# A change to a kernel

A Trainium2 kernel in Tile for eight cores. Each change is traced through the code before it is run; then its result is given, and at the end why.

## The inputs

From the reference program:

~~~python
kernel_name = 'mk_flamingo_gated_d1_seqx_r4_2bcc33'
~~~

The reference program's inputs, by name, type and shape, before any split over the cores:

~~~text
x: bfloat16 [8, 256, 512]
ctx_2048: bfloat16 [8, 256, 512]
mask_Bx1x2048_fk1: bfloat16 [8, 1, 512]
g_xattn: bfloat16 [1]
g_ffn: bfloat16 [1]
L0_xattn_Wq: bfloat16 [256, 256]
L0_xattn_bq: bfloat16 [256]
L0_xattn_Wk: bfloat16 [256, 256]
L0_xattn_bk: bfloat16 [256]
L0_xattn_Wv: bfloat16 [256, 256]
L0_xattn_bv: bfloat16 [256]
L0_ffn_Wr: bfloat16 [32, 512]
L0_ffn_U: bfloat16 [32, 512, 16]
L0_ffn_V: bfloat16 [32, 16, 512]
L0_ffn_attr: bfloat16 [32, 32]
L0_ffn_Wa: bfloat16 [1, 32]
~~~

## The kernel

This version passes the check below.

~~~python
from concourse import bass, mybir
from concourse.libnrt import PhysicalAddress
from concourse.masks import make_identity
from concourse.replica_groups import get_dma_mask_from_physical
import concourse.tile as tile
F32 = mybir.dt.float32
BF16 = mybir.dt.bfloat16
ALU = mybir.AluOpType
ACTF = mybir.ActivationFunctionType
ET = mybir.EngineType
AX = mybir.AxisListType
R8 = ("core_a", "core_b", "hbm")
T = 512
EPS = 1e-5
def input_shard_spec():
    return {
        "x": (R8, None, None),
        "ctx_2048": (R8, None, None),
        "mask_Bx1x2048_fk1": (R8, None, None),
    }
def logical_to_phys(logical, node):
    for k in range(128):
        pa = PhysicalAddress.from_phys(k, node_id=node)
        if pa.to_logical() == logical:
            return pa
    raise AssertionError(logical)
def kernel(tc: tile.TileContext, ins: dict, outs: list) -> None:
    nc = tc.nc
    x_d, c_d, m_d = ins["x"], ins["ctx_2048"], ins["mask_Bx1x2048_fk1"]
    out = outs[0]
    V, G, S, P = nc.vector, nc.gpsimd, nc.scalar, nc.tensor
    FG = [(0, 64), (64, 128), (192, 64)]
    with (
        tc.sbuf_pool(name="const", bufs=1) as cp,
        tc.sbuf_pool(name="work", bufs=2) as wp,
        tc.sbuf_pool(name="epool", bufs=6) as ep,
        tc.psum_pool(name="ps_s", bufs=3) as ps_s,
        tc.psum_pool(name="ps_acc", bufs=1) as ps_acc,
        tc.psum_pool(name="ps_w", bufs=1) as ps_w,
    ):
        x_sb = cp.tile([128, 2, T], BF16, name="x_sb")
        ctx_sb = cp.tile([128, 2, T], BF16, name="ctx_sb")
        w_sb = cp.tile([128, 3, 2, 256], BF16, name="w_sb")
        nc.sync.dma_start(out=x_sb[:, 0], in_=x_d[0, 0:128, :])
        S.dma_start(out=x_sb[:, 1], in_=x_d[0, 128:256, :])
        S.dma_start(out=w_sb[:, 0], in_=ins["L0_xattn_Wk"].rearrange("(a p) c -> p a c", p=128))
        nc.sync.dma_start(out=ctx_sb[:], in_=c_d[0].rearrange("(a p) t -> p a t", p=128))
        S.dma_start(out=w_sb[:, 1], in_=ins["L0_xattn_Wq"].rearrange("(a p) c -> p a c", p=128))
        S.preload_act_table_set("natural_log_exp_and_others")
        nc.sync.dma_start(out=w_sb[:, 2], in_=ins["L0_xattn_Wv"].rearrange("(a p) c -> p a c", p=128))
        ident = cp.tile([128, 128], BF16, name="ident")
        ones = cp.tile([128, 128], BF16, name="ones")
        zeros = cp.tile([128, 512], BF16, name="zeros")
        bpad = cp.tile([1, 2, 16, 32], BF16, name="bpad")
        wT = cp.tile([128, 2, 2, 16, 32], BF16, name="wT")
        V.memset(ones[:], 1.0)
        G.affine_select(ident[:], ones[:], [[-1, 128]], ALU.is_equal, 0.0, base=0, channel_multiplier=1)
        V.memset(bpad[:], 0.0)
        G.memset(zeros[:], 0.0)
        V.memset(bpad[:, 0, :, 16:17], 1.0)
        V.memset(bpad[:, 1, :, 17:18], 999424.0)
        V.memset(wT[:], 0.0)
        eps_t = cp.tile([128, 1], F32, name="eps_t")
        V.memset(eps_t[:], EPS)
        mhalf = cp.tile([128, 1], F32, name="mhalf")
        V.memset(mhalf[:], -0.5)
        bvb = cp.tile([128, 256], BF16, name="bvb")
        msk = cp.tile([128, 4], BF16, name="msk")
        gg = cp.tile([128, 2], BF16, name="gg")
        for bi, nm in enumerate(("L0_xattn_bk", "L0_xattn_bq")):
            G.dma_start(out=bpad[:, bi, :, 0:16], in_=ins[nm].rearrange("(o h d) -> o h d", o=1, d=16))
        G.dma_start(out=msk[:], in_=m_d[0, 0].rearrange("(p c) -> p c", c=4))
        G.dma_start(out=bvb[:], in_=ins["L0_xattn_bv"].rearrange("(o c) -> o c", o=1).broadcast_to([128, 256]))
        G.dma_start(out=gg[:, 0:1], in_=ins["g_xattn"].rearrange("(o c) -> o c", o=1).broadcast_to([128, 1]))
        G.dma_start(out=gg[:, 1:2], in_=ins["g_ffn"].rearrange("(o c) -> o c", o=1).broadcast_to([128, 1]))
        wr_sb = cp.tile([32, T], BF16, name="wr_sb")
        nc.sync.dma_start(out=wr_sb[:], in_=ins["L0_ffn_Wr"][:, :])
        attr_sb = cp.tile([32, 32], BF16, name="attr_sb")
        nc.sync.dma_start(out=attr_sb[:], in_=ins["L0_ffn_attr"][:, :])
        wa_sb = cp.tile([32, 1], BF16, name="wa_sb")
        nc.sync.dma_start(out=wa_sb[:], in_=ins["L0_ffn_Wa"].rearrange("o a -> a o"))
        u_sb = cp.tile([128, 32, 64], BF16, name="u_sb")
        nc.sync.dma_start(out=u_sb[:], in_=ins["L0_ffn_U"].rearrange("s (p c) r -> p s (c r)", c=4))
        v_sb = cp.tile([128, 4, T], BF16, name="v_sb")
        for qq in range(4):
            nc.sync.dma_start(
                out=v_sb[32 * qq : 32 * qq + 32],
                in_=ins["L0_ffn_V"].rearrange("s (m q) h -> q s m h", q=4)[qq],
            )
        xg = []
        for g, (lo, n) in enumerate(FG):
            xt = cp.tile([n, T], BF16, name=f"xg{g}")
            nc.sync.dma_start(out=xt[:], in_=x_d[0, lo : lo + n, :])
            xg.append(xt)
        st = cp.tile([128, 2, V.BN_STATS_DIM], F32, name="st")
        mv = cp.tile([128, 2, 2], F32, name="mv")
        xn = cp.tile([128, 2, T], BF16, name="xn")
        rstd = cp.tile([128, 2], F32, name="rstd")
        wvT = cp.tile([128, 2, 256], BF16, name="wvT")
        bias = cp.tile([128, 8], F32, name="bias")
        kT = cp.tile([128, 4, T], BF16, name="kT")
        qT = cp.tile([128, 4, T], BF16, name="qT")
        vaug = cp.tile([128, 4, 16, 17], BF16, name="vaug")
        def w_half(wi, o, pool, tag, eng):
            pt = pool.tile([128, 2, 128], BF16, name="pt", tag=tag)
            for a in range(2):
                P.transpose(pt[:, a], w_sb[:, wi, o, a * 128 : (a + 1) * 128], ident[:])
            eng(wT[:, wi, :, 8 * o : 8 * o + 8, 0:16], pt[:].rearrange("p a (h d) -> p a h d", d=16))
        def project(i, which, pool, tag, act=False):
            src = ctx_sb if which == 0 else xn
            dst = kT if which == 0 else qT
            pp = pool.tile([128, T], F32, name="pp", tag=tag)
            for a in range(2):
                P.matmul(
                    pp[:],
                    wT[:, which, a].rearrange("p h d -> p (h d)")[:, i * 128 : (i + 1) * 128],
                    src[:, a],
                    start=a == 0,
                    stop=a == 1,
                )
            o = dst[:, i].rearrange("k (c p) -> k c p", c=4)
            r = pp[:].rearrange("k (p c) -> k c p", c=4)
            b = bias[:, 4 * which + i : 4 * which + i + 1]
            if act == "split":
                S.activation(o[:, 0:2], r[:, 0:2], ACTF.Identity, bias=b)
                V.tensor_scalar(o[:, 2:4], r[:, 2:4], b, None, ALU.add)
            elif act:
                S.activation(o, r, ACTF.Identity, bias=b)
            else:
                V.tensor_scalar(o, r, b, None, ALU.add)
        def v_weights(pool, tag):
            pt = pool.tile([128, 2, 256], BF16, name="ptv", tag=tag)
            for a in range(2):
                for o in range(2):
                    P.transpose(pt[:, a, o * 128 : (o + 1) * 128], w_sb[:, 2, o, a * 128 : (a + 1) * 128], ident[:])
            V.tensor_copy(wvT[:], pt[:])
        bvm = cp.tile([128, 4, 256], BF16, name="bvm")
        def project_v():
            pp = ps_s.tile([128, 4, 256], F32, name="ppv", tag="sp")
            for c in range(4):
                for a in range(2):
                    P.matmul(
                        pp[:, c],
                        ctx_sb[:, a].rearrange("k (p c) -> k c p", c=4)[:, c],
                        wvT[:, a],
                        start=a == 0,
                        stop=a == 1,
                    )
            return pp
        def evac_v(pp):
            for c in range(4):
                V.scalar_tensor_tensor(
                    vaug[:, c, :, 0:16],
                    pp[:, c].rearrange("p (h d) -> p h d", d=16),
                    msk[:, c : c + 1],
                    bvm[:, c].rearrange("p (h d) -> p h d", d=16),
                    ALU.mult,
                    ALU.add,
                )
        tg = cp.tile([128, 2], F32, name="tg")
        tmg = cp.tile([128, 4], F32, name="tmg")
        def gates():
            S.activation(tg[:], gg[:], ACTF.Exp, scale=2.0)
            V.tensor_scalar(tg[:], tg[:], 1.0, None, ALU.add)
            V.reciprocal(tg[:], tg[:])
            V.tensor_scalar(tg[:], tg[:], -2.0, 1.0, ALU.mult, ALU.add)
            V.tensor_scalar(tmg[:], msk[:], tg[:, 0:1], None, ALU.mult)
        xc = cp.tile([128, 2, T], BF16, name="xc")
        xcT = cp.tile([128, 4, 256], BF16, name="xcT")
        wrT = cp.tile([128, 4, 33], BF16, name="wrT")
        uc = cp.tile([128, 4, T], BF16, name="uc")
        aw = cp.tile([128, 32], F32, name="aw")
        us = cp.tile([128, T], F32, name="us")
        usb = cp.tile([128, T], BF16, name="usb")
        def prep_x():
            for a in range(2):
                V.tensor_scalar(xc[:, a], x_sb[:, a], mv[:, a, 0:1], None, ALU.subtract)
            pt = ps_w.tile([128, 2, 4, 128], BF16, name="ptx", tag="w")
            for a in range(2):
                for c in range(4):
                    P.transpose(pt[:, a, c], xc[:, a].rearrange("k (p c) -> k c p", c=4)[:, c], ident[:])
            for a in range(2):
                V.tensor_copy(xcT[:, :, a * 128 : (a + 1) * 128], pt[:, a])
        def prep_router():
            wm = cp.tile([32, 1], F32, name="wm")
            wrc = cp.tile([32, T], BF16, name="wrc")
            V.tensor_reduce(wm[:], wr_sb[:], AX.X, ALU.add)
            V.tensor_scalar(wm[:], wm[:], 1.0 / T, None, ALU.mult)
            V.tensor_scalar(wrc[:], wr_sb[:], wm[:], None, ALU.subtract)
            pt = ps_w.tile([128, 5, 32], BF16, name="ptr", tag="w")
            for c in range(4):
                P.transpose(pt[:, c], wrc[:].rearrange("k (p c) -> k c p", c=4)[:, c], ident[0:32, 0:32])
            P.transpose(pt[0:32, 4], attr_sb[:], ident[0:32, 0:32])
            V.tensor_copy(wrT[:, :, 0:32], pt[:, 0:4])
            V.memset(wrT[:, :, 32:33], 1.0)
            atT = cp.tile([32, 32], BF16, name="atT")
            V.tensor_copy(atT[:], pt[0:32, 4])
            war = cp.tile([32, 128], BF16, name="war")
            V.tensor_copy(war[:], wa_sb[:].broadcast_to([32, 128]))
            pz = ps_w.tile([128, 32], F32, name="pz", tag="w")
            P.matmul(pz[:], war[:], atT[:], start=True, stop=True)
            S.activation(aw[:], pz[:], ACTF.Exp, scale=-1.0)
            V.tensor_scalar(aw[:], aw[:], 1.0, None, ALU.add)
            V.reciprocal(aw[:], aw[:])
        def prep_u():
            pu = ps_w.tile([128, T], F32, name="pu", tag="w")
            for c in range(4):
                P.matmul(
                    pu[:], ones[:, 0:128], u_sb[:, :, c * 16 : (c + 1) * 16], start=c == 0, stop=c == 3
                )
            um = cp.tile([128, T], F32, name="um")
            V.tensor_scalar(um[:], pu[:], 1.0 / T, None, ALU.mult)
            for c in range(4):
                G.tensor_tensor(
                    uc[:, c].rearrange("p (r s) -> p s r", r=16),
                    u_sb[:, :, c * 16 : (c + 1) * 16],
                    um[:].rearrange("p (s r) -> p s r", r=16),
                    ALU.subtract,
                )
        at_t = [cp.tile([128, 4, n], BF16, name=f"at{g}") for g, (lo, n) in enumerate(FG)]
        x2_t = [cp.tile([128, 4, n], BF16, name=f"x2_{g}") for g, (lo, n) in enumerate(FG)]
        sq_t = [cp.tile([128, 4, n], BF16, name=f"sq{g}") for g, (lo, n) in enumerate(FG)]
        GRP = [(0, 0), (1, 0), (1, 64), (2, 0)]
        lands = [cp.tile([n, 8, T], BF16, name=f"land{g}") for g, (lo, n) in enumerate(FG)]
        with tc.collective(
            replica_groups=[list(range(8))], shared_outs=[l[:] for l in lands], sems=3
        ) as cc:
            es = {}
            accs = {}
            def burst(n):
                i, c = divmod(n, 4)
                for pair in range(2):
                    sp = ps_s.tile([128, 2, T], F32, name="sp", tag="sp")
                    for jj in range(2):
                        j = pair * 2 + jj
                        P.matmul(
                            sp[:, jj],
                            kT[32 * j : 32 * j + 32, i, c * 128 : (c + 1) * 128],
                            qT[32 * j : 32 * j + 32, i, :],
                            start=True,
                            stop=True,
                        )
                    e = ep.tile([128, 2, T], BF16, name="e")
                    S.activation(e[:], sp[:], ACTF.Exp, scale=0.25)
                    es[n, pair] = e
            def pv(n, pair):
                i, c = divmod(n, 4)
                first = c == 0 and pair == 0
                if first:
                    accs[i] = ps_acc.tile([128, T], F32, name="acc", tag="acc")
                av = accs[i][:, 0:272].rearrange("p (c h e) -> p c h e", c=4, h=4)
                e = es.pop((n, pair))
                for jj in range(2):
                    j = pair * 2 + jj
                    for tcn in range(4):
                        P.matmul(
                            av[:, tcn, j],
                            e[:, jj, tcn * 128 : (tcn + 1) * 128],
                            vaug[:, c, 4 * i + j],
                            start=first and jj == 0 and tcn == 0,
                            stop=pair == 1 and c == 3 and jj == 1 and tcn == 3,
                            skip_group_check=True,
                        )
            def normalise(i, last):
                g, off = GRP[i]
                av = accs[i][:, 0:272].rearrange("p (c h e) -> p c h e", c=4, h=4)
                at, x2, sq = (t[:, :, off : off + 64] for t in (at_t[g], x2_t[g], sq_t[g]))
                r = wp.tile([128, 4, 4], F32, name="r")
                V.tensor_scalar(r[:], av[:, :, :, 16], 1e-36, None, ALU.max)
                V.reciprocal(r[:], r[:])
                V.tensor_tensor(r[:], r[:], tmg[:].unsqueeze(2).broadcast_to([128, 4, 4]), ALU.mult)
                V.tensor_tensor(
                    at.rearrange("p c (h d) -> p c h d", d=16),
                    av[:, :, :, 0:16],
                    r[:].unsqueeze(3).broadcast_to([128, 4, 4, 16]),
                    ALU.mult,
                )
                E = V if last else G
                E.tensor_tensor(x2, at, xcT[:, :, 64 * i : 64 * i + 64], ALU.add)
                E.tensor_tensor(sq, x2, x2, ALU.mult)
            def ffn(g):
                lo, n = FG[g]
                last = g == 2
                at, x2, sq = at_t[g], x2_t[g], sq_t[g]
                def bank(shape, nm):
                    if last:
                        return ps_s.tile(shape, F32, name=nm, tag="sp")
                    return ps_w.tile(shape, F32, name=nm, tag="w")
                sc = bank([n, 40], "sc")
                for c in range(4):
                    P.matmul(sc[:, 0:33], x2[:, c], wrT[:, c], start=c == 0, stop=c == 3)
                for c in range(4):
                    P.matmul(sc[:, 33:34], sq[:, c], ones[:, 0:1], start=c == 0, stop=c == 3)
                scs = wp.tile([n, 34], F32, name=f"scs{g}")
                V.tensor_copy(scs[:], sc[:, 0:34])
                hu = bank([128, 4, n], "hu")
                for m in range(4):
                    for c in range(4):
                        P.matmul(hu[:, m], uc[:, c, m * 128 : (m + 1) * 128], x2[:, c], start=c == 0, stop=c == 3)
                hus = wp.tile([128, 4, n], BF16, name=f"hus{g}")
                mean = wp.tile([n, 1], F32, name=f"mean{g}")
                var = wp.tile([n, 1], F32, name=f"var{g}")
                rs = wp.tile([n, 1], F32, name=f"rs{g}")
                V.tensor_scalar(mean[:], scs[:, 32:33], 1.0 / T, None, ALU.mult)
                V.tensor_tensor(var[:], mean[:], mean[:], ALU.mult)
                V.scalar_tensor_tensor(var[:], scs[:, 33:34], 1.0 / T, var[:], ALU.mult, ALU.subtract)
                if last:
                    S.activation(rs[:], var[:], ACTF.Ln, bias=eps_t[0:n])
                    S.activation(rs[:], rs[:], ACTF.Exp, scale=-0.5)
                else:
                    V.tensor_scalar(var[:], var[:], EPS, None, ALU.add)
                    G.tensor_tensor(rs[:], var[:], mhalf[0:n], ALU.pow)
                m8 = wp.tile([n, 8], F32, name=f"m8{g}")
                V.max(m8[:], scs[:, 0:32])
                d = wp.tile([n, 32], F32, name=f"d{g}")
                V.tensor_scalar(d[:], scs[:, 0:32], m8[:, 0:1], None, ALU.subtract)
                p = wp.tile([n, 32], F32, name=f"p{g}")
                z = wp.tile([n, 1], F32, name=f"z{g}")
                S.activation(p[:], d[:], ACTF.Exp, scale=rs[:], accum_out=z[:])
                V.tensor_copy(hus[:], hu[:])
                xs = wp.tile([n, T], F32, name=f"xs{g}")
                def attn_back(dst, start):
                    for c in range(4):
                        P.matmul(
                            dst[:, c * 128 : (c + 1) * 128], at[:, c], ident[:], start=start, stop=True,
                            skip_group_check=True,
                        )
                if last:
                    xa = bank([n, T], "xa")
                    attn_back(xa, True)
                    V.tensor_tensor(
                        xs[:].rearrange("k (p c) -> k c p", c=4),
                        xa[:].rearrange("k (c p) -> k c p", c=4),
                        xg[g][:].rearrange("k (p c) -> k c p", c=4),
                        ALU.add,
                    )
                yield
                mp = wp.tile([n, 4, 32], BF16, name=f"mp{g}")
                s2 = wp.tile([n, 1], F32, name=f"s2{g}")
                ga = wp.tile([n, 1], F32, name=f"ga{g}")
                junk = wp.tile([n, 32], F32, name=f"junk{g}")
                V.scalar_tensor_tensor(
                    mp[:],
                    scs[:, 0:32].unsqueeze(1).broadcast_to([n, 4, 32]),
                    m8[:, 1:2],
                    p[:].unsqueeze(1).broadcast_to([n, 4, 32]),
                    ALU.is_ge,
                    ALU.mult,
                    accum_out=s2[:],
                )
                gx = bank([128, n], "gx")
                P.matmul(gx[:], mp[:].rearrange("k q s -> k (q s)"), ident[0:n, 0:n], start=True, stop=True)
                hg = wp.tile([128, 4, n], BF16, name=f"hg{g}")
                V.tensor_tensor(hg[:], gx[:].unsqueeze(1).broadcast_to([128, 4, n]), hus[:], ALU.mult)
                V.scalar_tensor_tensor(junk[:], mp[:, 0], 4.0, aw[0:n], ALU.mult, ALU.mult, accum_out=ga[:])
                rr = wp.tile([n, 1], F32, name=f"rr{g}")
                co = wp.tile([n, 1], F32, name=f"co{g}")
                V.scalar_tensor_tensor(rr[:], z[:], 4e-8, s2[:], ALU.mult, ALU.add)
                V.reciprocal(rr[:], rr[:])
                V.tensor_tensor(co[:], ga[:], rr[:], ALU.mult)
                V.tensor_scalar(co[:], co[:], 0.8, 3.6, ALU.mult, ALU.add)
                V.tensor_tensor(co[:], co[:], rr[:], ALU.mult)
                V.tensor_tensor(co[:], co[:], rs[:], ALU.mult)
                V.tensor_tensor(co[:], co[:], tg[0:n, 1:2], ALU.mult)
                yield
                if not last:
                    xa = bank([n, T], "xa")
                    attn_back(xa, True)
                    V.tensor_tensor(
                        xs[:].rearrange("k (p c) -> k c p", c=4),
                        xa[:].rearrange("k (c p) -> k c p", c=4),
                        xg[g][:].rearrange("k (p c) -> k c p", c=4),
                        ALU.add,
                    )
                y = bank([n, T], "y")
                for m in range(4):
                    P.matmul(y[:], hg[:, m], v_sb[:, m], start=m == 0, stop=m == 3)
                yo = wp.tile([n, T], BF16, name=f"yo{g}")
                V.scalar_tensor_tensor(yo[:], y[:], co[:], xs[:], ALU.mult, ALU.add)
                send(g, yo)
            def send(g, yo):
                lo, n = FG[g]
                sem = cc.sems[g]
                for arm in tc.SwitchCoreId([ET.Pool, ET.SP], n=128):
                    base = arm.logical - arm.logical % 8
                    rank = arm.logical % 8
                    pas = [logical_to_phys(base + r, arm.node_id_4) for r in range(8)]
                    masks = [get_dma_mask_from_physical(pa.phys, pas[0].phys) for pa in pas]
                    if rank:
                        cc.remote_dma(
                            lands[g][:, rank],
                            yo[:],
                            remote_sem=sem,
                            pid=pas[0].pnc,
                            routing_id=pas[0].rid,
                            dma_engine_mask=masks[rank],
                        )
                    else:
                        if g == 0:
                            cc.wait_entry_barrier(synchronizes=[l[:] for l in lands])
                        nc.sync.dma_start(out=out[0, lo : lo + n, :], in_=yo[:])
                        cc.wait_inc(sem, sum(bin(m).count("1") for m in masks[1:]), acquire=[lands[g][:]])
                        nc.sync.dma_start(
                            out=out[1:8, lo : lo + n, :].rearrange("b t h -> t b h"), in_=lands[g][:, 1:8]
                        )
            with tc.manual_schedule(engines={ET.PE, ET.DVE, ET.Activation}):
                warm = ps_w.tile([128, T], F32, name="warm", tag="w")
                for _ in range(9):
                    P.matmul(warm[:], zeros[:, 0:128], zeros[:], start=True, stop=True)
                V.bn_stats(st[:, 0], x_sb[:, 0])
                V.bn_stats(st[:, 1], x_sb[:, 1])
                for a in range(2):
                    V.bn_aggr(mv[:, a], st[:, a : a + 1])
                S.activation(rstd[:], mv[:, :, 1], ACTF.Ln, bias=eps_t[:])
                S.activation(rstd[:], rstd[:], ACTF.Exp, scale=-0.5)
                w_half(0, 0, ps_s, "sp", S.copy)
                bps = ps_acc.tile([128, 8], F32, name="bps", tag="acc")
                for n in range(8):
                    P.matmul(
                        bps[:, n : n + 1],
                        bpad[:, n // 4].rearrange("o h d -> o (h d)")[:, (n % 4) * 128 : (n % 4 + 1) * 128],
                        ones[0:1, 0:1],
                        start=True,
                        stop=True,
                    )
                S.copy(bias[:], bps[:])
                for _ in range(2):
                    P.matmul(warm[:], zeros[:, 0:128], zeros[:], start=True, stop=True)
                w_half(1, 0, ps_s, "sp", V.tensor_copy)
                for a in range(2):
                    V.tensor_scalar(xn[:, a], x_sb[:, a], mv[:, a, 0:1], rstd[:, a : a + 1], ALU.subtract, ALU.mult)
                project(0, 0, ps_s, "sp", act=True)
                v_weights(ps_w, "w")
                project(0, 1, ps_s, "sp", act="split")
                for c in range(4):
                    G.tensor_copy(vaug[:, c, :, 16], msk[:, c : c + 1].broadcast_to([128, 16]))
                    V.tensor_scalar(bvm[:, c], bvb[:], msk[:, c : c + 1], None, ALU.mult)
                ppv = project_v()
                gates()
                burst(0)
                evac_v(ppv)
                gens = {}
                def step(g):
                    def run():
                        if g not in gens:
                            gens[g] = ffn(g)
                        next(gens[g], None)
                    return run
                def proj(i, w):
                    return lambda: project(i, w, ps_w, "w")
                fill = {
                    0: [lambda: w_half(0, 1, ps_w, "w", V.tensor_copy), lambda: w_half(1, 1, ps_w, "w", V.tensor_copy)],
                    1: [proj(1, 0)],
                    2: [proj(1, 1)],
                    3: [prep_x],
                    4: [prep_u],
                    5: [proj(2, 0)],
                    6: [proj(2, 1), prep_router],
                    7: [proj(3, 0)],
                    8: [proj(3, 1)],
                    9: [step(0)],
                    11: [step(0)],
                    12: [step(0)],
                    13: [step(1)],
                    15: [step(1)],
                }
                for n in range(16):
                    if n < 15:
                        burst(n + 1)
                    if n > 0:
                        pv(n - 1, 1)
                        if n % 4 == 0:
                            normalise(n // 4 - 1, False)
                    if n % 4 != 0:
                        pv(n, 0)
                    for f in fill.get(n, []):
                        f()
                    if n % 4 == 0:
                        pv(n, 0)
                step(1)()
                pv(15, 1)
                normalise(3, True)
                for _ in range(3):
                    step(2)()
~~~

## The check

Each version is built for the chip and then run in the instruction-level simulator with its race detector on. The run must end, and the outputs must be finite and agree with the reference within bounds. A version can fail by a data race, a semaphore race, a deadlock, NaN or inf, wrong values, a read of memory that it has not written, or a refusal by the build. The simulator fills memory that was never written with NaN and refuses most reads of bytes that still belong to an earlier tile. Tile gives a tile its slot at its first write; tiles of one tag take their slots in the order in which the code first writes them, while other ready work may be reordered; a deadlock over slots is found when the kernel is built.

## Change 1, to the kernel above

~~~diff
--- before.py
+++ after.py
@@ -29,7 +29,7 @@
     x_d, c_d, m_d = ins["x"], ins["ctx_2048"], ins["mask_Bx1x2048_fk1"]
     out = outs[0]
     V, G, S, P = nc.vector, nc.gpsimd, nc.scalar, nc.tensor
-    FG = [(0, 64), (64, 128), (192, 64)]
+    FG = [(0, 128), (128, 64), (192, 64)]
     with (
         tc.sbuf_pool(name="const", bufs=1) as cp,
         tc.sbuf_pool(name="work", bufs=2) as wp,
@@ -50,18 +50,18 @@
         nc.sync.dma_start(out=w_sb[:, 2], in_=ins["L0_xattn_Wv"].rearrange("(a p) c -> p a c", p=128))
         ident = cp.tile([128, 128], BF16, name="ident")
         ones = cp.tile([128, 128], BF16, name="ones")
-        zeros = cp.tile([128, 512], BF16, name="zeros")
         bpad = cp.tile([1, 2, 16, 32], BF16, name="bpad")
         wT = cp.tile([128, 2, 2, 16, 32], BF16, name="wT")
         V.memset(ones[:], 1.0)
         G.affine_select(ident[:], ones[:], [[-1, 128]], ALU.is_equal, 0.0, base=0, channel_multiplier=1)
         V.memset(bpad[:], 0.0)
-        G.memset(zeros[:], 0.0)
         V.memset(bpad[:, 0, :, 16:17], 1.0)
         V.memset(bpad[:, 1, :, 17:18], 999424.0)
         V.memset(wT[:], 0.0)
         eps_t = cp.tile([128, 1], F32, name="eps_t")
         V.memset(eps_t[:], EPS)
+        ones_t = cp.tile([128, 128], BF16, name="ones_t")
+        V.memset(ones_t[:], 1.0 / T)
         mhalf = cp.tile([128, 1], F32, name="mhalf")
         V.memset(mhalf[:], -0.5)
         bvb = cp.tile([128, 256], BF16, name="bvb")
@@ -118,6 +118,13 @@
                     start=a == 0,
                     stop=a == 1,
                 )
+            kq[i, which] = pp
+            if act is not None:
+                evac_kq(i, which, act)
+        kq = {}
+        def evac_kq(i, which, act):
+            pp = kq.pop((i, which))
+            dst = kT if which == 0 else qT
             o = dst[:, i].rearrange("k (c p) -> k c p", c=4)
             r = pp[:].rearrange("k (p c) -> k c p", c=4)
             b = bias[:, 4 * which + i : 4 * which + i + 1]
@@ -167,11 +174,8 @@
             V.tensor_scalar(tmg[:], msk[:], tg[:, 0:1], None, ALU.mult)
         xc = cp.tile([128, 2, T], BF16, name="xc")
         xcT = cp.tile([128, 4, 256], BF16, name="xcT")
-        wrT = cp.tile([128, 4, 33], BF16, name="wrT")
-        uc = cp.tile([128, 4, T], BF16, name="uc")
+        wrT = cp.tile([128, 4, 32], BF16, name="wrT")
         aw = cp.tile([128, 32], F32, name="aw")
-        us = cp.tile([128, T], F32, name="us")
-        usb = cp.tile([128, T], BF16, name="usb")
         def prep_x():
             for a in range(2):
                 V.tensor_scalar(xc[:, a], x_sb[:, a], mv[:, a, 0:1], None, ALU.subtract)
@@ -182,17 +186,11 @@
             for a in range(2):
                 V.tensor_copy(xcT[:, :, a * 128 : (a + 1) * 128], pt[:, a])
         def prep_router():
-            wm = cp.tile([32, 1], F32, name="wm")
-            wrc = cp.tile([32, T], BF16, name="wrc")
-            V.tensor_reduce(wm[:], wr_sb[:], AX.X, ALU.add)
-            V.tensor_scalar(wm[:], wm[:], 1.0 / T, None, ALU.mult)
-            V.tensor_scalar(wrc[:], wr_sb[:], wm[:], None, ALU.subtract)
             pt = ps_w.tile([128, 5, 32], BF16, name="ptr", tag="w")
             for c in range(4):
-                P.transpose(pt[:, c], wrc[:].rearrange("k (p c) -> k c p", c=4)[:, c], ident[0:32, 0:32])
+                P.transpose(pt[:, c], wr_sb[:].rearrange("k (p c) -> k c p", c=4)[:, c], ident[0:32, 0:32])
             P.transpose(pt[0:32, 4], attr_sb[:], ident[0:32, 0:32])
-            V.tensor_copy(wrT[:, :, 0:32], pt[:, 0:4])
-            V.memset(wrT[:, :, 32:33], 1.0)
+            V.tensor_copy(wrT[:], pt[:, 0:4])
             atT = cp.tile([32, 32], BF16, name="atT")
             V.tensor_copy(atT[:], pt[0:32, 4])
             war = cp.tile([32, 128], BF16, name="war")
@@ -202,25 +200,11 @@
             S.activation(aw[:], pz[:], ACTF.Exp, scale=-1.0)
             V.tensor_scalar(aw[:], aw[:], 1.0, None, ALU.add)
             V.reciprocal(aw[:], aw[:])
-        def prep_u():
-            pu = ps_w.tile([128, T], F32, name="pu", tag="w")
-            for c in range(4):
-                P.matmul(
-                    pu[:], ones[:, 0:128], u_sb[:, :, c * 16 : (c + 1) * 16], start=c == 0, stop=c == 3
-                )
-            um = cp.tile([128, T], F32, name="um")
-            V.tensor_scalar(um[:], pu[:], 1.0 / T, None, ALU.mult)
-            for c in range(4):
-                G.tensor_tensor(
-                    uc[:, c].rearrange("p (r s) -> p s r", r=16),
-                    u_sb[:, :, c * 16 : (c + 1) * 16],
-                    um[:].rearrange("p (s r) -> p s r", r=16),
-                    ALU.subtract,
-                )
         at_t = [cp.tile([128, 4, n], BF16, name=f"at{g}") for g, (lo, n) in enumerate(FG)]
         x2_t = [cp.tile([128, 4, n], BF16, name=f"x2_{g}") for g, (lo, n) in enumerate(FG)]
+        xz_t = [cp.tile([128, 4, n], BF16, name=f"xz{g}") for g, (lo, n) in enumerate(FG)]
         sq_t = [cp.tile([128, 4, n], BF16, name=f"sq{g}") for g, (lo, n) in enumerate(FG)]
-        GRP = [(0, 0), (1, 0), (1, 64), (2, 0)]
+        GRP = [(0, 0), (0, 64), (1, 0), (2, 0)]
         lands = [cp.tile([n, 8, T], BF16, name=f"land{g}") for g, (lo, n) in enumerate(FG)]
         with tc.collective(
             replica_groups=[list(range(8))], shared_outs=[l[:] for l in lands], sems=3
@@ -264,7 +248,7 @@
             def normalise(i, last):
                 g, off = GRP[i]
                 av = accs[i][:, 0:272].rearrange("p (c h e) -> p c h e", c=4, h=4)
-                at, x2, sq = (t[:, :, off : off + 64] for t in (at_t[g], x2_t[g], sq_t[g]))
+                at, x2 = (t[:, :, off : off + 64] for t in (at_t[g], x2_t[g]))
                 r = wp.tile([128, 4, 4], F32, name="r")
                 V.tensor_scalar(r[:], av[:, :, :, 16], 1e-36, None, ALU.max)
                 V.reciprocal(r[:], r[:])
@@ -277,106 +261,123 @@
                 )
                 E = V if last else G
                 E.tensor_tensor(x2, at, xcT[:, :, 64 * i : 64 * i + 64], ALU.add)
-                E.tensor_tensor(sq, x2, x2, ALU.mult)
             def ffn(g):
                 lo, n = FG[g]
                 last = g == 2
-                at, x2, sq = at_t[g], x2_t[g], sq_t[g]
+                at, x2, xz, sq = at_t[g], x2_t[g], xz_t[g], sq_t[g]
                 def bank(shape, nm):
                     if last:
                         return ps_s.tile(shape, F32, name=nm, tag="sp")
                     return ps_w.tile(shape, F32, name=nm, tag="w")
-                sc = bank([n, 40], "sc")
+                def attn_back(dst, start):
+                    for c in range(4):
+                        P.matmul(
+                            dst.rearrange("k (p c) -> k c p", c=4)[:, c], at[:, c], ident[:], start=start and c == 0,
+                            stop=not start and c == 3, skip_group_check=True,
+                        )
+                if last:
+                    big = bank([128, 2, T], "big")
+                    stt, hu = big[:, 0], big[:, 1, 0 : 4 * n].rearrange("k (m t) -> k m t", m=4)
+                else:
+                    stt = bank([128, T], "stt")[:]
+                mean, sc, ss = stt[:, 0:n], stt[0:n, 128:160], stt[0:n, 160:161]
                 for c in range(4):
-                    P.matmul(sc[:, 0:33], x2[:, c], wrT[:, c], start=c == 0, stop=c == 3)
+                    P.matmul(mean, ones_t[:], at[:, c], start=c == 0, stop=c == 3)
+                V.tensor_tensor(xz[:], x2[:], mean.unsqueeze(1).broadcast_to([128, 4, n]), ALU.subtract)
+                V.tensor_tensor(sq[:], xz[:], xz[:], ALU.mult)
+                if not last:
+                    yield
                 for c in range(4):
-                    P.matmul(sc[:, 33:34], sq[:, c], ones[:, 0:1], start=c == 0, stop=c == 3)
-                scs = wp.tile([n, 34], F32, name=f"scs{g}")
-                V.tensor_copy(scs[:], sc[:, 0:34])
-                hu = bank([128, 4, n], "hu")
+                    P.matmul(sc, xz[:, c], wrT[:, c], start=c == 0, stop=c == 3)
+                for c in range(4):
+                    P.matmul(ss, sq[:, c], ones_t[:, 0:1], start=c == 0, stop=c == 3)
+                if not last:
+                    scs = wp.tile([n, 33], F32, name=f"scs{g}")
+                    V.tensor_copy(scs[:], stt[0:n, 128:161])
+                    sc, ss = scs[:, 0:32], scs[:, 32:33]
+                    hu = bank([128, 4, n], "hu")[:]
                 for m in range(4):
                     for c in range(4):
-                        P.matmul(hu[:, m], uc[:, c, m * 128 : (m + 1) * 128], x2[:, c], start=c == 0, stop=c == 3)
-                hus = wp.tile([128, 4, n], BF16, name=f"hus{g}")
-                mean = wp.tile([n, 1], F32, name=f"mean{g}")
-                var = wp.tile([n, 1], F32, name=f"var{g}")
+                        P.matmul(
+                            hu[:, m],
+                            u_sb[:].rearrange("p s (c r) -> p c r s", c=4)[:, c, 4 * m : 4 * m + 4],
+                            xz[:, c],
+                            start=c == 0,
+                            stop=c == 3,
+                        )
                 rs = wp.tile([n, 1], F32, name=f"rs{g}")
-                V.tensor_scalar(mean[:], scs[:, 32:33], 1.0 / T, None, ALU.mult)
-                V.tensor_tensor(var[:], mean[:], mean[:], ALU.mult)
-                V.scalar_tensor_tensor(var[:], scs[:, 33:34], 1.0 / T, var[:], ALU.mult, ALU.subtract)
                 if last:
-                    S.activation(rs[:], var[:], ACTF.Ln, bias=eps_t[0:n])
+                    S.activation(rs[:], ss, ACTF.Ln, bias=eps_t[0:n])
                     S.activation(rs[:], rs[:], ACTF.Exp, scale=-0.5)
                 else:
-                    V.tensor_scalar(var[:], var[:], EPS, None, ALU.add)
+                    var = wp.tile([n, 1], F32, name=f"var{g}")
+                    V.tensor_scalar(var[:], ss, EPS, None, ALU.add)
                     G.tensor_tensor(rs[:], var[:], mhalf[0:n], ALU.pow)
                 m8 = wp.tile([n, 8], F32, name=f"m8{g}")
-                V.max(m8[:], scs[:, 0:32])
+                V.max(m8[:], sc)
                 d = wp.tile([n, 32], F32, name=f"d{g}")
-                V.tensor_scalar(d[:], scs[:, 0:32], m8[:, 0:1], None, ALU.subtract)
+                V.tensor_scalar(d[:], sc, m8[:, 0:1], None, ALU.subtract)
                 p = wp.tile([n, 32], F32, name=f"p{g}")
                 z = wp.tile([n, 1], F32, name=f"z{g}")
                 S.activation(p[:], d[:], ACTF.Exp, scale=rs[:], accum_out=z[:])
-                V.tensor_copy(hus[:], hu[:])
-                xs = wp.tile([n, T], F32, name=f"xs{g}")
-                def attn_back(dst, start):
-                    for c in range(4):
-                        P.matmul(
-                            dst[:, c * 128 : (c + 1) * 128], at[:, c], ident[:], start=start, stop=True,
-                            skip_group_check=True,
-                        )
+                hus = wp.tile([128, 4, n], BF16, name=f"hus{g}")
+                V.tensor_copy(hus[:], hu)
                 if last:
-                    xa = bank([n, T], "xa")
-                    attn_back(xa, True)
-                    V.tensor_tensor(
-                        xs[:].rearrange("k (p c) -> k c p", c=4),
-                        xa[:].rearrange("k (c p) -> k c p", c=4),
-                        xg[g][:].rearrange("k (p c) -> k c p", c=4),
-                        ALU.add,
-                    )
-                yield
+                    late = bank([128, 2, T], "late")
+                    gx = late[:, 0, 0:n]
+                    xa = late[0:n, 1]
+                    P.matmul(xa, ident[:, 64:128], x_sb[:, 1], start=True, stop=False, skip_group_check=True)
+                    attn_back(xa, False)
+                    xs = wp.tile([n, T], F32, name=f"xs{g}")
+                    S.copy(xs[:], xa)
+                else:
+                    yield
                 mp = wp.tile([n, 4, 32], BF16, name=f"mp{g}")
                 s2 = wp.tile([n, 1], F32, name=f"s2{g}")
                 ga = wp.tile([n, 1], F32, name=f"ga{g}")
                 junk = wp.tile([n, 32], F32, name=f"junk{g}")
+                hg = wp.tile([128, 4, n], BF16, name=f"hg{g}")
                 V.scalar_tensor_tensor(
                     mp[:],
-                    scs[:, 0:32].unsqueeze(1).broadcast_to([n, 4, 32]),
+                    sc.unsqueeze(1).broadcast_to([n, 4, 32]),
                     m8[:, 1:2],
                     p[:].unsqueeze(1).broadcast_to([n, 4, 32]),
                     ALU.is_ge,
                     ALU.mult,
                     accum_out=s2[:],
                 )
-                gx = bank([128, n], "gx")
-                P.matmul(gx[:], mp[:].rearrange("k q s -> k (q s)"), ident[0:n, 0:n], start=True, stop=True)
-                hg = wp.tile([128, 4, n], BF16, name=f"hg{g}")
-                V.tensor_tensor(hg[:], gx[:].unsqueeze(1).broadcast_to([128, 4, n]), hus[:], ALU.mult)
+                def expand(src):
+                    P.matmul(gx, src[:].rearrange("k q s -> k (q s)"), ident[0:n, 0:n], start=True, stop=True)
+                    V.tensor_tensor(hg[:], gx.unsqueeze(1).broadcast_to([128, 4, n]), hus[:], ALU.mult)
+                if last:
+                    expand(mp)
                 V.scalar_tensor_tensor(junk[:], mp[:, 0], 4.0, aw[0:n], ALU.mult, ALU.mult, accum_out=ga[:])
                 rr = wp.tile([n, 1], F32, name=f"rr{g}")
                 co = wp.tile([n, 1], F32, name=f"co{g}")
+                rt = wp.tile([n, 1], F32, name=f"rt{g}")
                 V.scalar_tensor_tensor(rr[:], z[:], 4e-8, s2[:], ALU.mult, ALU.add)
+                V.tensor_tensor(rt[:], rs[:], tg[0:n, 1:2], ALU.mult)
                 V.reciprocal(rr[:], rr[:])
-                V.tensor_tensor(co[:], ga[:], rr[:], ALU.mult)
-                V.tensor_scalar(co[:], co[:], 0.8, 3.6, ALU.mult, ALU.add)
-                V.tensor_tensor(co[:], co[:], rr[:], ALU.mult)
-                V.tensor_tensor(co[:], co[:], rs[:], ALU.mult)
-                V.tensor_tensor(co[:], co[:], tg[0:n, 1:2], ALU.mult)
-                yield
+                V.tensor_tensor(rt[:], rt[:], rr[:], ALU.mult)
+                V.scalar_tensor_tensor(co[:], ga[:], 0.8, rr[:], ALU.mult, ALU.mult)
+                V.scalar_tensor_tensor(co[:], co[:], 3.6, rt[:], ALU.add, ALU.mult)
                 if not last:
-                    xa = bank([n, T], "xa")
-                    attn_back(xa, True)
-                    V.tensor_tensor(
-                        xs[:].rearrange("k (p c) -> k c p", c=4),
-                        xa[:].rearrange("k (c p) -> k c p", c=4),
-                        xg[g][:].rearrange("k (p c) -> k c p", c=4),
-                        ALU.add,
-                    )
+                    mpc = wp.tile([n, 4, 32], BF16, name=f"mpc{g}")
+                    V.tensor_scalar(mpc[:], mp[:], co[:], None, ALU.mult)
+                    gx = bank([128, n], "gx")[:]
+                    expand(mpc)
+                    yield
                 y = bank([n, T], "y")
+                yo = wp.tile([n, T], BF16, name=f"yo{g}")
+                if not last:
+                    attn_back(y[:], True)
                 for m in range(4):
-                    P.matmul(y[:], hg[:, m], v_sb[:, m], start=m == 0, stop=m == 3)
-                yo = wp.tile([n, T], BF16, name=f"yo{g}")
-                V.scalar_tensor_tensor(yo[:], y[:], co[:], xs[:], ALU.mult, ALU.add)
+                    P.matmul(y[:], hg[:, m], v_sb[:, m], start=last and m == 0, stop=m == 3, skip_group_check=True)
+                if last:
+                    V.scalar_tensor_tensor(yo[:], y[:], co[:], xs[:], ALU.mult, ALU.add)
+                else:
+                    yield
+                    V.tensor_tensor(yo[:], y[:], xg[g][:], ALU.add)
                 send(g, yo)
             def send(g, yo):
                 lo, n = FG[g]
@@ -405,15 +406,20 @@
                         )
             with tc.manual_schedule(engines={ET.PE, ET.DVE, ET.Activation}):
                 warm = ps_w.tile([128, T], F32, name="warm", tag="w")
-                for _ in range(9):
-                    P.matmul(warm[:], zeros[:, 0:128], zeros[:], start=True, stop=True)
+                def warm_up(k):
+                    for _ in range(k):
+                        P.matmul(warm[:, 0:128], ones[:], ones[:], start=True, stop=True)
+                warm_up(24)
                 V.bn_stats(st[:, 0], x_sb[:, 0])
                 V.bn_stats(st[:, 1], x_sb[:, 1])
                 for a in range(2):
                     V.bn_aggr(mv[:, a], st[:, a : a + 1])
+                w_half(0, 0, ps_s, "sp", S.copy)
                 S.activation(rstd[:], mv[:, :, 1], ACTF.Ln, bias=eps_t[:])
                 S.activation(rstd[:], rstd[:], ACTF.Exp, scale=-0.5)
-                w_half(0, 0, ps_s, "sp", S.copy)
+                warm_up(5)
+                project(0, 0, ps_s, "sp", act=None)
+                w_half(1, 0, ps_s, "sp", S.copy)
                 bps = ps_acc.tile([128, 8], F32, name="bps", tag="acc")
                 for n in range(8):
                     P.matmul(
@@ -424,20 +430,17 @@
                         stop=True,
                     )
                 S.copy(bias[:], bps[:])
-                for _ in range(2):
-                    P.matmul(warm[:], zeros[:, 0:128], zeros[:], start=True, stop=True)
-                w_half(1, 0, ps_s, "sp", V.tensor_copy)
+                evac_kq(0, 0, True)
                 for a in range(2):
                     V.tensor_scalar(xn[:, a], x_sb[:, a], mv[:, a, 0:1], rstd[:, a : a + 1], ALU.subtract, ALU.mult)
-                project(0, 0, ps_s, "sp", act=True)
+                warm_up(2)
+                project(0, 1, ps_s, "sp", act="split")
                 v_weights(ps_w, "w")
-                project(0, 1, ps_s, "sp", act="split")
+                burst(0)
+                ppv = project_v()
                 for c in range(4):
                     G.tensor_copy(vaug[:, c, :, 16], msk[:, c : c + 1].broadcast_to([128, 16]))
-                    V.tensor_scalar(bvm[:, c], bvb[:], msk[:, c : c + 1], None, ALU.mult)
-                ppv = project_v()
-                gates()
-                burst(0)
+                    G.tensor_scalar(bvm[:, c], bvb[:], msk[:, c : c + 1], None, ALU.mult)
                 evac_v(ppv)
                 gens = {}
                 def step(g):
@@ -448,37 +451,37 @@
                     return run
                 def proj(i, w):
                     return lambda: project(i, w, ps_w, "w")
+                def half(w):
+                    return lambda: w_half(w, 1, ps_w, "w", V.tensor_copy)
                 fill = {
-                    0: [lambda: w_half(0, 1, ps_w, "w", V.tensor_copy), lambda: w_half(1, 1, ps_w, "w", V.tensor_copy)],
+                    0: [half(0), half(1)],
                     1: [proj(1, 0)],
                     2: [proj(1, 1)],
-                    3: [prep_x],
-                    4: [prep_u],
-                    5: [proj(2, 0)],
-                    6: [proj(2, 1), prep_router],
-                    7: [proj(3, 0)],
-                    8: [proj(3, 1)],
+                    3: [gates, prep_x],
+                    4: [proj(2, 0)],
+                    5: [proj(2, 1)],
+                    6: [prep_router, proj(3, 0)],
+                    7: [proj(3, 1)],
                     9: [step(0)],
-                    11: [step(0)],
+                    10: [step(0)],
                     12: [step(0)],
-                    13: [step(1)],
+                    13: [step(0), step(1)],
+                    14: [step(0), step(1)],
                     15: [step(1)],
                 }
                 for n in range(16):
                     if n < 15:
                         burst(n + 1)
-                    if n > 0:
+                    if n > 0 and n % 4 == 0:
                         pv(n - 1, 1)
-                        if n % 4 == 0:
-                            normalise(n // 4 - 1, False)
-                    if n % 4 != 0:
-                        pv(n, 0)
+                        normalise(n // 4 - 1, False)
                     for f in fill.get(n, []):
                         f()
-                    if n % 4 == 0:
-                        pv(n, 0)
+                    if n > 0 and n % 4 != 0:
+                        pv(n - 1, 1)
+                    pv(n, 0)
+                pv(15, 1)
                 step(1)()
-                pv(15, 1)
                 normalise(3, True)
-                for _ in range(3):
-                    step(2)()
+                step(1)()
+                step(2)()
~~~

### Trace

1. The diff in order.
- `FG` becomes (0,128), (128,64), (192,64). It sizes `xg`, `at_t`, `x2_t`, `sq_t`, the new `xz_t`, and `lands`. `GRP` follows.
- `zeros` goes and `ones_t` (1/512) arrives.
- `project` splits, with `evac_kq` and the dict `kq`.
- `wrT` loses a column; `uc`, `us`, `usb` and `prep_u` go; the router is uncentred.
- `normalise` no longer writes `sq`.
- `ffn` is rewritten: `stt` (tag "w") or `big`/`late` (tag "sp"), centring by matmul, `u_sb` as stationary operand, `mpc`, and four yields for g<2.
- The prologue is reordered, `warm_up` is added, and `bvm` moves to G.
- `fill` and the loop order change.

2. `FG`/`GRP`. Head groups 0 and 1 write `at_t[0]` columns 0:64 and 64:128; group 2 writes `at_t[1]`, group 3 writes `at_t[2]`. `normalise(1)` runs at n=8 and `step(0)` first at n=9. `normalise(2)` runs at n=12 and `step(1)` first at n=13. Every column is written before it is read, and `send` covers 128+64+64=256 rows.

3. Removed names. Is `zeros`, `uc` or `prep_u` still read? `warm_up` uses `ones`, `fill` has no `prep_u`, and the hidden matmul reads `u_sb`. No dangling name remains.

4. `project(0, 0, ..., act=None)` parks `pp` in `kq`, and `evac_kq(0, 0, True)` comes after `S.copy(bias[:], bps[:])`. Tag "sp" has 3 slots: pt, pp(k), pt, then pp(q) takes the first pt's slot, which `S.copy` has read. `burst(0)` takes the next two. `ppv` needs pp(q), whose evacuation is emitted earlier. Each wait points backwards in the code, so the prologue does not cycle on "sp". On tag "w", the last `warm_up(2)` precedes `v_weights`.

5. `G.tensor_scalar(bvm[:, c], bvb[:], msk[:, c : c + 1], ...)`: operands are all in SBUF, so the ban on GpSimd touching PSUM is not met. The scalar is bf16; the Trainium skill permits a [P,1] operand at its own dtype for the Vector engine and does not say for GpSimd. This leaves a small doubt about the build.

6. The arithmetic of `ffn`. `mean` is the sum of `at` times 1/512 over four chunks; `xc` is already centred, so `xz` is centred up to rounding. `ss` is the variance directly. Uncentred `wr_sb` and `u_sb` against centred `xz` give the former products. The slice `[:, c, 4 * m : 4 * m + 4]` orders its 128 columns as (r, s), as `uc` did. `co` equals (0.8·ga·rr+3.6)·rr·rs·tg, as before.

7. Does a start flag damage a neighbour in `stt`? The PSUM page says that `first_mm` clears bits over the bank, not data. `mean` is read by V before `sc` starts, since `sc` needs `xz`; `sc` is complete before `ss` starts. In `attn_back(y[:], True)` only c=0 starts, and c=1..3 land on cleared bits and overwrite strided columns; the `hg` matmuls with start False then add. For the last group, `ident[:, 64:128]` picks x rows 192..255, and `attn_back(xa, False)` adds. These values are sound.

8. Acc and e slots. At n=4, `pv(3,1)` and `normalise(0)` come before `pv(4,0)`, which first writes the next acc. For `ep`, five e tiles are live at once of 6, and (n+1,1) reuses (n-2,1), consumed at iteration n-1. Both work out.

9. Projections. `burst(4)` at n=3 needs group 1, filled at 1 and 2. `burst(8)` at n=7 needs group 2, filled at 4 and 5. `burst(12)` at n=11 needs group 3, filled at 6 and 7. `gates` at n=3 precedes `normalise(0)`. All arrive in time.

10. Tag "w" during `ffn`. The pool is `tc.psum_pool(name="ps_w", bufs=1)`, so there is one slot. The yields for g<2 stand: (a) after `sq`; (b) the `else: yield` after the `hus` copy; (c) after `expand(mpc)`; (d) after the y matmuls, before `V.tensor_tensor(yo[:], y[:], xg[g][:], ALU.add)`.

Group 0 by hand:
- n=9, to (a): `stt0` holds the slot and stays live.
- n=10, to (b): `sc` and `ss` finish `stt0`, `scs` reads it, then `hu0` takes the slot and `hus` reads it.
- n=11: no fill.
- n=12, to (c): `gx0` takes the slot and `hg` reads it.
- n=13, to (d): `y0` takes the slot, and its eight matmuls are issued. Nothing has read it.

11. Does another "w" tile come before `y0` is read? `13: [step(0), step(1)]` runs `step(1)` immediately after. That enters `ffn(1)`, where `last` is False, so `stt = bank([128, T], "stt")[:]` takes tag "w" and `P.matmul(mean, ones_t[:], at[:, c], ...)` is its first write. The only slot still belongs to `y0`.

The read that releases `y0` is the `yo` add, emitted by the first `step(0)` of `14: [step(0), step(1)]`. Before that, n=13 emits on V `V.tensor_tensor(xz[:], x2[:], mean...)` and the `sq` product for group 1.

The chain is therefore:
- PE's `mean` matmul for g=1 waits for the release of `y0`.
- That release waits for V's `yo` add.
- The `yo` add stands behind V's `xz` for g=1.
- That `xz` waits for PE's `mean`.

The block is `tc.manual_schedule(engines={ET.PE, ET.DVE, ET.Activation})`, by its name a schedule that takes the order of PE and DVE from the code, so the add should not move ahead of `xz`.

12. Could spare space break the cycle? "sp" takes 3 × 4 KiB = 6 banks, "acc" one and "w" one, for all 8 banks; the diff changes no `bufs`. No second slot exists for "w".

13. Could the order be saved by the tag rule? First writes already follow code order, `y0` then `stt1`; swapping them is not available, and the DVE order closes the loop either way.

14. The rest of the schedule. Group 1 uses five steps: 13, 14, 15, and two after the loop. The last group's `big` and `late` lie in "sp", and its own `y` comes after them with three slots. No second cycle shows there.

15. Weighing. The value changes, start flags and projection order hold. The bf16 scalar on G is a weak doubt that would show as a refusal. The one-slot cycle between `y0`, `stt1` and DVE's ordered `xz` and `yo` holds on every schedule that keeps the manual order, and is found while the kernel is built. The forecast is a deadlock over the "w" slot.

Verdict before the run: it deadlocks (chance of passing: 5 in 100).

### Result

The version was refused by the build.

~~~text
AssertionError: matmul: the stationary operand (lhsT) lowers to [[2048, 128], [1, 4], [64, 32]], which must be a [K, M] pattern with exactly one free dimension (got 3 dims including the partition dim); slice or rearrange lhsT so its free dims merge (the compiler back end: "RHS AP can only have one free dimension")
~~~

## Trying a fix

The message rejects the stationary operand of the `hu` matmul. In `u_sb` [128, 32, 64], 2048 is the partition step; `4 * m : 4 * m + 4` gives [1, 4] over r, and s gives [64, 32]. Unit step times 4 is not 64, so they cannot merge. The change replaced `uc`, whose 128 columns were contiguous, with this view. The repair needs an uncentred copy ordered (c, r, s); one copy keeps the four-chunk matmul and the row order of `gx` and `v_sb`. No other printed stationary operand has two unmergeable free dimensions. The refusal comes before slots are placed, so step 11's cycle remains: `stt` of group 1 needs `y` of group 0 read first. Group 0 therefore takes its third step at n=11 and its last at n=13, ahead of group 1.

~~~diff
--- before.py
+++ after.py
@@ -186,4 +186,7 @@
             for a in range(2):
                 V.tensor_copy(xcT[:, :, a * 128 : (a + 1) * 128], pt[:, a])
+        uc = cp.tile([128, 64, 32], BF16, name="uc")
+        def prep_u():
+            G.tensor_copy(uc[:].rearrange("p k s -> p s k"), u_sb[:])
         def prep_router():
             pt = ps_w.tile([128, 5, 32], BF16, name="ptr", tag="w")
@@ -301,5 +304,5 @@
                         P.matmul(
                             hu[:, m],
-                            u_sb[:].rearrange("p s (c r) -> p c r s", c=4)[:, c, 4 * m : 4 * m + 4],
+                            uc[:, 16 * c + 4 * m : 16 * c + 4 * m + 4].rearrange("p r s -> p (r s)"),
                             xz[:, c],
                             start=c == 0,
@@ -459,5 +462,5 @@
                     2: [proj(1, 1)],
                     3: [gates, prep_x],
-                    4: [proj(2, 0)],
+                    4: [prep_u, proj(2, 0)],
                     5: [proj(2, 1)],
                     6: [prep_router, proj(3, 0)],
@@ -465,7 +468,8 @@
                     9: [step(0)],
                     10: [step(0)],
+                    11: [step(0)],
                     12: [step(0)],
                     13: [step(0), step(1)],
-                    14: [step(0), step(1)],
+                    14: [step(1)],
                     15: [step(1)],
                 }
~~~

Each stationary slice now holds four adjacent rows of 32, one run of 128. The copy adds 4 KiB per partition, in place of the same-sized old `uc`, and is emitted at n=4, before the first use at n=10. Group 0 now takes steps at 9 to 13, so its `yo` add precedes group 1's first "w" tile. Group 1 still gets five steps. What remains is a fault in the rewritten tail that the refusal hid, such as bounds or strided accumulation. Chance of passing: 82 in 100.

The patched version passed the check.

The pass confirms that the single-run operand is accepted and that the rewritten arithmetic agrees with the reference; the patched version was not run on a chip. The merge test in the text before the patch is the wrong way round. In the message the outer free dimension is [1, 4] and the inner one is [64, 32], and two such dimensions merge only where the outer step equals the inner step times the inner count. Here 1 is not 64 × 32 = 2048. In the patched `uc` slice the outer pair is [32, 4] and the inner pair is [1, 32], and 32 = 1 × 32, so they merge into one run of 128. The patch cures the refusal for the check. It gives up the removal of `uc`, adding a GpSimd copy, while the centring stays gone. The new `fill` steps were not tested apart from the copy, so the run does not prove the slot cycle. The code shows no further place to mend.

## Why change 1 failed

The deciding rule is the builder's own, given in its message: the stationary operand may have only one free dimension. The earlier kernel was protected by `uc`, from which it sliced `uc[:, c, m * 128 : (m + 1) * 128]`, one contiguous run. Its one matmul that read `u_sb` directly, in `prep_u`, took it as the moving operand.

On a chip. The build refuses this version, so no program exists and nothing reaches a chip.

The trace in hindsight. Step 6 stopped short. The 128 columns of the slice do come in (r, s) order, but the step never asked whether that view is legal as lhsT. Step 3 likewise noted that the matmul reads `u_sb` and checked only the name.

The slot cycle of steps 10 to 14 holds up on recount from the code: group 0's `y` keeps the single "w" slot at n=13 while `stt` of group 1 needs it. It was never put to the test, because the assertion came first. The patched version lacks it: with `11: [step(0)]` and `14: [step(1)]`, group 0's `yo` add is emitted at n=13, ahead of `step(1)`.

Step 15's only doubt about a refusal was the bf16 scalar of step 5. The patched version keeps `G.tensor_scalar(bvm[:, c], ...)` and passes, which answers that doubt for the check.

To carry over. When a change drops a packed copy and feeds a rearranged view straight to a matmul as the stationary operand, write out its steps and counts and check that the free dims merge into one (each outer step equal to the next inner step times its count), as well as that the column order is right.
